# A change to a kernel

A Trainium2 kernel in Tile. Each change is traced through the code before it is run; then its result is given, and at the end why.

## The inputs

From the reference program:

~~~python
kernel_name = 'mk_cond_resid_d4_seqx_r4_20ee24'
~~~

The reference program's inputs, by name, type and shape:

~~~text
x: float32 [4, 512, 512]
cond_2048: float32 [4, 512]
L0_cond_W_emb: float32 [512, 1024]
L0_cond_b_emb: float32 [1024]
L0_cond_g_norm: float32 [512]
L0_cond_W_qkv: float32 [512, 1536]
L0_cond_g_q: float32 [32]
L0_cond_g_k: float32 [32]
L0_cond_W_out: float32 [512, 512]
L1_cond_W_ih: float32 [512, 1536]
L1_cond_W_hh: float32 [512, 1536]
L1_cond_b_ih: float32 [1536]
L1_cond_b_hh: float32 [1536]
L3_cond_b: float32 [512]
~~~

## The kernel

This version passes the check below. Parts that the changes do not touch are left out, as marked.

~~~python
from contextlib import ExitStack
import concourse.bass as bass
import concourse.tile as tile
from concourse import mybir
from concourse.masks import make_identity
F16 = mybir.dt.float16
F32 = mybir.dt.float32
I32 = mybir.dt.int32
AF = mybir.ActivationFunctionType
ALU = mybir.AluOpType
AX = mybir.AxisListType
ENG = mybir.EngineType
B, T, D, H = 4, 512, 512, 16
P = 128
NB = T // 32
EPS = 1e-6
WS = 256.0
IWS = 1.0 / WS
KS_SCALE = 32.0
PE_SLOT = 1550
SC_ = 225
SLOT0, NS0 = 1900, 40
OFF2 = 120
WARM = 384
GI_T = 2
PR0 = {k: (-180, 2) for k in ("LK", "S", "TP", "AV")}
PR0["RL"] = (-140, 0)
PR = dict(LX=(86, 0), XH=(-226, 0), Q=(-27, 0), R=(-389, 0), ON=(-294, 0),
          TO=(-110, 0), WO=(-65, 0), GI=(-82, 0), C1=(130, 0),
          TX=(130, 0), LK=(159, 1.1), S=(4, 4.8), TP=(52, 4.7), AV=(115, 2.6))
PR1 = dict(PR, ON=(305, 0), TO=(-313, 0), WO=(-28, 0), GI=(-131, 0),
           LK=(128, 0.3), S=(67, 5.1), TP=(100, 6.1), AV=(-432, 6.6))
COLS = {SC_: 384, 680: 256, 137: 64, 150: 128, 330: 128, 140: 256, 111: 256, 123: 256}
INS = {SC_: 16, 137: 16, 680: 8, 330: 16, 111: 4}
PE_INS, PART, INS0, NS1 = 76, 750, 110, 64
DVE_B, ACT_B, POOL_B = 1130, 1900, 3300
class Task:
    def __init__(self, name, deps=(), chunks=(), stages=(), acq=(), rel=(), settle=0, stage_lag=None, after=(), prio=0):
        self.name, self.deps, self.chunks, self.stages = name, list(deps), list(chunks), list(stages)
        self.acq, self.rel, self.settle = list(acq), list(rel), settle
        self.after = list(after)
        self.prio = prio
        self.ci = 0
        self.si = 0
        self.started = False
        self.pe_step = None
        self.next_stage = None
        self.done = None
        self.stage_lag = stage_lag or [1] * len(self.stages)
class Queue:
    def __init__(self, caps):
        self.free = dict(caps)
        self.pending = []
        self.step = 0
    def add(self, tasks):
        self.pending = sorted(self.pending + list(tasks), key=lambda t: t.prio)
    def _ready(self, t):
        return (all(d.done is not None and d.done <= self.step for d in t.deps)
                and all(d.started for d in t.after))
    def _start(self, t):
        if t.started:
            return True
        if not self._ready(t):
            return False
        need = {}
        for tag in t.acq:
            need[tag] = need.get(tag, 0) + 1
        if any(self.free[tag] < n for tag, n in need.items()):
            return False
        for tag in t.acq:
            self.free[tag] -= 1
        t.started = True
        return True
    def _finish_chunks(self, t):
        t.pe_step = self.step
        t.next_stage = self.step + (t.stage_lag[0] if t.stages else 0)
        if not t.stages:
            self._complete(t)
    def _complete(self, t):
        t.done = self.step + t.settle
        for tag in t.rel:
            self.free[tag] += 1
    def head(self, budget):
        left = dict(budget)
        for t in self.pending:
            if t.done is not None:
                continue
            if not t.chunks and not t.started and self._start(t):
                t.pe_step = self.step
                t.next_stage = self.step
                if not t.stages:
                    self._complete(t)
                    continue
            if t.started and t.ci >= len(t.chunks) and t.si < len(t.stages) and t.next_stage <= self.step:
                ops = t.stages[t.si]
                cost = {}
                for e, c, _ in ops:
                    cost[e] = cost.get(e, 0) + c
                if all(left.get(e, 1e9) >= c or left.get(e) == budget.get(e) for e, c in cost.items()):
# ... lines 100 to 103 left out
                    t.si += 1
                    if t.si == len(t.stages):
                        self._complete(t)
                    else:
                        t.next_stage = self.step + t.stage_lag[t.si]
        self.pending = [t for t in self.pending if t.done is None]
    def pe(self, budget, ins=1e9, parts=(1e9,)):
        left = budget
        self.cols = 0
        for part in parts:
            for t in self.pending:
                if t.done is not None or t.ci >= len(t.chunks):
                    continue
                if not self._start(t):
                    continue
                turn = part if t.name[0] in "GWQ" else 1e9
                while t.ci < len(t.chunks):
                    c, fn = t.chunks[t.ci]
                    if c > min(left, turn) or INS.get(c, 2) > ins:
                        break
                    fn()
                    left -= c
                    turn -= c
                    ins -= INS.get(c, 2)
                    self.cols += COLS.get(c, 512)
                    t.ci += 1
                if t.ci == len(t.chunks):
                    self._finish_chunks(t)
        self.pending = [t for t in self.pending if t.done is None]
        return budget - left
    def flush(self, until, budget=1e9, fill=None, hook={}):
        n = 0
        while not all(t.done is not None and t.done <= self.step for t in until):
            self.head({})
            used = self.pe(budget)
            if fill:
                fill(used)
            self.step += 1
            n += 1
            if n in hook:
                hook[n]()
            assert n < 10000, [t.name for t in until if t.done is None]
def body(ctx, tc, x, cond, W_emb, b_emb, g_norm, W_qkv, g_q, g_k, W_out, W_ih, W_hh, b_ih, b_hh, L3_b, out):
    nc = tc.nc
    PS = bass.MemoryType.PSUM
    cst = ctx.enter_context(tc.tile_pool(name="cst", bufs=1))
    drm = ctx.enter_context(tc.tile_pool(name="drm", bufs=1, space=bass.MemoryType.DRAM))
    pg = ctx.enter_context(tc.tile_pool(name="pg", bufs=1, space=PS))
    pb = ctx.enter_context(tc.tile_pool(name="pb", bufs=1, space=PS))
    X = pg.tile([P, 256], F32, name="X")
    NN = cst.tile([P, 16, 4], F32, name="N")
    Yb = pg.tile([P, 512], F32, name="Y")
    Y, idle = Yb[:, 0:128], Yb[:, 128:512]
    def pm(name):
        return pb.tile([P, 512], F32, name=name, tag="m", bufs=2)
    ident = cst.tile([P, P], F32, name="ident")
    make_identity(nc, ident)
    wsI = cst.tile([P, P], F32, name="wsI")
    nc.vector.tensor_scalar(wsI, ident, WS, 1.0, ALU.mult, ALU.mult)
    bones = cst.tile([P, 32], F32, name="bones")
    nc.vector.memset(bones, 0.0)
    nc.vector.tensor_reduce(bones[:, 0:4], ident.rearrange("p (q s) -> p q s", q=4), AX.X, ALU.add)
    def rowmask(n, sel):
        m = cst.tile([P, 1], F32, name=n)
        nc.vector.tensor_reduce(m, sel(ident.rearrange("p (q b s) -> p q b s", q=4, b=8)), AX.XY, ALU.add)
        return m
    mr = mz = rowmask("mr", lambda v: v[:, :, 0, :])
    mh, mn = rowmask("mh", lambda v: v[:, :, 0:4, 1]), rowmask("mn", lambda v: v[:, :, 0:4, 3])
    rows = cst.tile([34, P], F32, name="rows")
    VT = cst.tile([P, 34], F32, name="VT")
    gnT, beT, l3T = VT[:, 0:4], VT[:, 4:12], VT[:, 12:16]
    condT = VT[:, 16:32].rearrange("p (b j) -> p j b", j=4)
    gkk = cst.tile([P, 1], F32, name="gkk")
    def load_rows():
# ... lines 178 to 184 left out
        pvt = pm("pvt")
        nc.tensor.transpose(pvt[:, 0:34], rows, ident[0:34, 0:34])
        nc.vector.tensor_copy(VT, pvt[:, 0:34])
        nc.vector.tensor_tensor(gkk, VT[:, 32:33], VT[:, 33:34], ALU.mult)
        nc.vector.tensor_scalar(gkk, gkk, float(32.0 ** -0.5) * KS_SCALE, 1.0, ALU.mult, ALU.mult)
    AC = cst.tile([P, 4, 4], F32, name="AC")
    SC = cst.tile([P, 4, 4], F32, name="SC")
    RS = cst.tile([P, NB], F32, name="RS")
    Whi = cst.tile([P, 4, 3, D], F16, name="Whi")
    Wlo = cst.tile([P, 4, 3, D], F16, name="Wlo")
    V = cst.tile([P, 16, D], F32, name="V")
    KH = cst.tile([P, 4, B, T], F16, name="KH")
    KL = cst.tile([P, 4, B, T], F16, name="KL")
    CB = cst.tile([P, 3, P], F32, name="CB")
    zz = cst.tile([P, 512], F16, name="zz")
    ZT = [cst.tile([P, 2, 16, 4], F32, name=f"ZT{i}") for i in range(2)]
    D0 = [cst.tile([P, 16, 2], F32, name=f"D0{i}") for i in range(2)]
    BX = [cst.tile([P, 4, 2, 4], F16, name=f"BX{i}") for i in range(2)]
    BY = [cst.tile([P, 4, 4, 4], F16, name=f"BY{i}") for i in range(2)]
    for i in range(2):
        nc.gpsimd.memset(ZT[i], 1.0)
        nc.gpsimd.memset(ZT[i][:, :, :, 0:1], 0.0)
        nc.gpsimd.memset(D0[i], 0.0)
    nc.gpsimd.memset(zz, 0.0)
    def clear(n=1):
        for _ in range(n):
            nc.tensor.matmul(X, zz[:, 0:128], zz[:, 0:256], start=True, stop=True, skip_group_check=True)
    def keep_warm(n, to=None):
        for _ in range(n):
            nc.tensor.matmul(idle if to is None else to, zz[:, 0:128], zz[:, 0:384], start=to is not None, stop=True, skip_group_check=True)
    nc.tensor.matmul(Yb, zz[:, 0:128], zz, start=True, stop=True, skip_group_check=True)
    clear()
    XD = [drm.tile([P, 2, 4, B, P], F16, name=f"XD{k}") for k in range(4)]
    WD = {n: drm.tile([P, 2, 4, D], F16, name=f"WD{n}") for n in ("o", "q", "r", "z", "n")}
    GD = [drm.tile([4, B, 32, 3, P], F32, name=f"GD{i}") for i in range(NB)]
    def rsqrt_ops(dst, v, n, pool, e):
        y = pool.tile([P, n], F32, name="nw_y", tag=f"nwy{n}", bufs=2)
# ... lines 222 to 224 left out
        vh = pool.tile([P, n], F32, name="nw_v", tag=f"nwv{n}", bufs=2)
        e.tensor_scalar(vh, v, -0.5, 1.0, ALU.mult, ALU.mult)
        yield 1
        for it in range(3):
            t = pool.tile([P, n], F32, name="nw_t", tag=f"nwt{n}", bufs=2)
            e.tensor_tensor(t, y, y, ALU.mult)
            yield 1
            t2 = pool.tile([P, n], F32, name="nw_u", tag=f"nwu{n}", bufs=2)
            e.tensor_tensor(t2, t, vh, ALU.mult)
            yield 1
            o = dst if it == 2 else pool.tile([P, n], F32, name="nw_y", tag=f"nwy{n}", bufs=2)
            if e is nc.vector:
                e.scalar_tensor_tensor(o, t2, 1.5, y, ALU.add, ALU.mult)
            else:
                t3 = pool.tile([P, n], F32, name="nw_w", tag=f"nww{n}", bufs=2)
                e.tensor_scalar(t3, t2, 1.0, 1.5, ALU.mult, ALU.add)
                e.tensor_tensor(o, t3, y, ALU.mult)
            y = o
            yield 1
    def rsqrt(*a):
        for _ in rsqrt_ops(*a):
            pass
    EARLY = ("rt", "qh", "ql", "sq", "rv", "rq", "mx", "nb", "ls", "rqs", "nrq")
    ear = ctx.enter_context(tc.tile_pool(name="ear", bufs=1))
    def at(name, shape, dt=F32, bufs=1, tag=None):
        return (ear if name in EARLY else att).tile(shape, dt, name=name, tag=tag or name, bufs=bufs)
    def x_rows(i):
        return x[:, 32 * i:32 * i + 32, :]
    def load_x(i):
        xb = at("xb", [P, D], bufs=3)
        nc.sync.dma_start(xb, x_rows(i))
        return xb
    def transpose4(dst, src, js=range(4)):
        for j in js:
            nc.tensor.transpose(dst[:, 128 * j:128 * j + 128], src[:, 128 * j:128 * j + 128], ident)
    def ab(t):
        return t.rearrange("p j b -> p (j b)").unsqueeze(2).to_broadcast([P, 16, 32])
    def lt(name, shape, dt=F32, bufs=1, tag=None):
        return lat.tile(shape, dt, name=name, tag=tag or name, bufs=bufs)
    WR = {}
    def load_w(n):
        WR[n] = lt(f"WR{n}", [P, 2, 4, D], F16)
        nc.sync.dma_start(WR[n], WD[n])
    X1, XN_, XT_ = {}, {}, {}
    last = dict(S=[], TP=[], R=[])
    mid = {}
    q_ = Queue(dict(m=2, s=3, O=1, P=4, PT=4, xb=3, xhl=1, QS=3, q=1, o=1, gi=1, x1=3, L=3))
    def block_tasks(i):
        first, pre_q = i == 0, i < 2
        tl = []
        s = {}
        def add(name, h=0, **k):
            pr = (PR0, PR1)[i] if i < 2 else PR
            p, dp = pr[name[:2] if name[:2] in pr else name[0]]
            t = Task(name, prio=100 * i + p + dp * h + (OFF2 if i == 2 and p < 0 else 0), **k)
            tl.append(t)
            return t
        def ldx():
            s["xb"] = load_x(i)
        def ldxh(n):
            def f():
                if n == 0:
                    XN_[i // 4] = at("xhl", [P, 2, 4, B, P], F16)
                nc.sync.dma_start(XN_[i // 4][:, n // 4, n % 4], XD[i // 4][:, n // 4, n % 4])
            return f
        if not first:
            LX = add(f"LX{i}", acq=[] if pre_q else ["xb"], stages=[[("DMA", 0, ldx)]], settle=3)
        if i == 2 or (i > 2 and i % 4 == 0):
            XT_[i // 4] = add(f"XH{i}", deps=[XT_[i // 4 - 1]] if i > 2 else [], acq=["xhl"], stages=[[("DMA", 0, ldxh(n))] for n in range(8)], settle=4)
        def turn(dst, src, tag="m"):
            def piece(j):
                def f():
                    if j == 0:
                        s[dst] = pb.tile([P, 512], F32, name="pt_", tag=tag, bufs=2)
                    transpose4(s[dst], s[src], (j,))
                return f
            return [(150, piece(j)) for j in range(4)]
        MMS = [(a, w, k) for a, w in ((0, 0), (1, 0), (0, 1)) for k in range(4)]
        def qch(j, part):
            def f():
                if j == 0 and part == 0:
                    s["pq"] = pm("pq")
                for n in range(2 * part, 2 * part + 2):
                        a, wi, k = MMS[n]
                        xa = s[("xh", "xl")[a]] if pre_q else XN_[i // 4][:, a]
                        xa = xa[:, k, :, 32 * (i % 4):32 * (i % 4) + 32]
                        o = s["pq"][:, 128 * j:128 * j + 128].rearrange("p (b t) -> p b t", b=4)
                        nc.tensor.matmul(o, (s["wq"] if pre_q else WR["q"])[:, wi, k, 128 * j:128 * j + 128], xa, start=(n == 0), stop=(n == 11))
            return f
        def qs0():
            s["qh"] = at("qh", [P, 4, P], F16, bufs=3)
            s["sq"] = at("sq", [P, 4, P])
            f4 = s["pq"].rearrange("p (j t) -> p j t", j=4)
            nc.scalar.activation(s["qh"], f4, AF.Copy, scale=IWS)
            nc.scalar.activation(s["sq"], f4, AF.Square, scale=IWS)
        def qs1():
            s["ql"] = at("ql", [P, 4, P], F16, bufs=3)
            f4 = s["pq"].rearrange("p (j t) -> p j t", j=4)
            nc.vector.scalar_tensor_tensor(s["ql"], f4, IWS, s["qh"], ALU.mult, ALU.subtract)
        if not pre_q:
            Q = add(f"Q{i}", deps=[XT_[i // 4]] + last["R"], after=mid.get(i - 2, []), acq=["m", "q", "QS"], chunks=[(140, qch(j, u)) for j in range(4) for u in range(6)],
                    stages=[[("ACT", 960, qs0)], [("DVE", 600, qs1)]], rel=["m"] + (["xhl"] if i % 4 == 3 else []))
        def rch():
            s["pr"] = pm("pr")
            for b in range(B):
                nc.tensor.matmul(s["pr"][32 * b:32 * b + 32, 0:128].rearrange("p (j t) -> p j t", j=4), bones,
                                 s["sq"][:, :, 32 * b:32 * b + 32], start=True, stop=True, skip_group_check=True)
        def rs0():
# ... lines 333 to 341 left out
            if not pre_q:
                s["nw"] = rsqrt_ops(rq, v, 16, ear, nc.gpsimd)
                for _ in range(6):
                    next(s["nw"])
        def rs2():
            for _ in s["nw"]:
                pass
            rs1()
        def rs1():
            rq = s["rs"][0]
            s["rqs"] = at("rqs", [P, 16], bufs=3)
            nc.gpsimd.tensor_scalar(s["rqs"], rq, 1.0 / KS_SCALE, 1.0, ALU.mult, ALU.mult)
            s["nrq"] = at("nrq", [P, 16], bufs=3)
            nc.gpsimd.tensor_scalar(s["nrq"], rq, -1.0 / KS_SCALE, 1.0, ALU.mult, ALU.mult)
        if pre_q:
            R = Task(f"R{i}")
# ... lines 358 to 360 left out
        else:
            R = add(f"R{i}", deps=[Q], acq=["m", "L"], chunks=[(330, rch)], stages=[[("DVE", 410, rs0), ("Pool", 1300, lambda: None)], [("Pool", 2000, rs2)]], rel=["m", "q"], settle=1)
        last["R"] = [R]
        s["ks"], s["PX"], s["PT"] = {}, {}, {}
        STask = {}
# ... lines 366 to 368 left out
        def sch(j, q, u):
            def f():
                if u == 0:
                    for r in (q, q + 1):
                        s[("s", j, r)] = pb.tile([P, 512], F32, name="ps", tag="s", bufs=3)
                x_, k_ = (("qh", KH), ("qh", KL), ("ql", KH))[u]
                for b in range(B):
                    for r in (q, q + 1):
                        R_ = slice(32 * r, 32 * r + 32)
                        nc.tensor.matmul(s[("s", j, r)][32 * b:32 * b + 32, :], s[x_][R_, j, 32 * b:32 * b + 32], k_[R_, j, b, :],
                                         start=(u == 0), stop=(u == 2), skip_group_check=True)
            return f
        def smax(j, q):
            def f():
                h = 4 * j + q
                nc.vector.tensor_reduce(s["mx"][:, h:h + 1], s[("s", j, q)], AX.X, ALU.max)
                (nc.vector if first else nc.gpsimd).tensor_tensor(s["nb"][:, h:h + 1], s["mx"][:, h:h + 1], s["nrq"][:, h:h + 1], ALU.mult)
            return f
        def sexp(j, q):
            def f():
                h = 4 * j + q
                pe_ = at("PX", [P, D], bufs=4)
                s["PX"][h] = pe_
                nc.scalar.activation(pe_, s[("s", j, q)], AF.Exp, bias=s["nb"][:, h:h + 1], scale=s["rqs"][:, h:h + 1],
                                     accum_out=s["ls"][:, h:h + 1])
            return f
        def tpch(h, ps=False):
            def piece(j):
                def f():
                    if j == 0:
                        s[("pt", h)] = pb.tile([P, 512], F32, name="ptp", tag="s" if ps else "m", bufs=3 if ps else 2)
                    transpose4(s[("pt", h)], s["PX"][h], (j,))
                return f
            return [(150, piece(j)) for j in range(4)]
        def tps(h):
            def f():
                s["PT"][h] = at("PT", [P, 4, P], bufs=4)
                pt_ = s["PT"][h].rearrange("p k t -> p (k t)")
                if first and h % 2:
                    nc.vector.tensor_copy(pt_, s[("pt", h)])
                else:
                    nc.scalar.activation(pt_, s[("pt", h)], AF.Copy)
            return f
        def avch(h, kt):
            def f():
                if h == 0 and kt == 0:
                    s["po"] = pb.tile([P, 512], F32, name="po", tag="O", bufs=1)
                for b in range(B):
                    nc.tensor.matmul(s["po"][32 * b:32 * b + 32, 32 * h:32 * h + 32],
                                     s["PT"][h][:, kt, 32 * b:32 * b + 32], V[:, 4 * b + kt, 32 * h:32 * h + 32],
                                     start=(kt == 0), stop=(kt == 3), skip_group_check=True)
            return f
        for j in range(4):
            for q in range(4):
                h = 4 * j + q
                if q % 2 == 0:
                    SP = add(f"SP{i}.{h}", h, deps=[R], acq=["s", "s", "P", "P"], after=last["S"], chunks=[(SC_, sch(j, q, u)) for u in range(3)], settle=1)
                    last["S"] = [SP]
                STask[h] = add(f"S{i}.{h}", h, deps=[SP],
                               stages=[[("DVE", 600, smax(j, q)), ("Pool", 150, lambda: None)], [("ACT", 720, sexp(j, q))]],
                               rel=["s"], settle=int(first))
                TPs[h] = add(f"TP{i}.{h}", h, deps=[STask[h]], after=last["TP"], acq=["m", "PT"], chunks=tpch(h),
                             stages=[[("ACT", 490, tps(h))]], rel=["m", "P"], settle=int(first))
                last["TP"] = [TPs[h]]
                if i and h == 14:
                    mid[i] = [TPs[h]]
                dep = [TPs[h]] + ([prev_av] if prev_av else [])
                AVs[h] = add(f"AV{i}.{h}", h, deps=dep, chunks=[(137, avch(h, kt)) for kt in range(4)],
                             acq=["O"] if h == 0 else [], rel=["PT"])
                prev_av = AVs[h]
        def recip():
            s["rl"] = at("rl", [P, 16])
            nc.vector.reciprocal(s["rl"], s["ls"])
        def on():
            recip()
            rl = s["rl"]
            s["o"] = at("o", [P, D])
            nc.vector.tensor_tensor(s["o"].rearrange("p (h d) -> p h d", h=16), s["po"].rearrange("p (h d) -> p h d", h=16),
                                    rl.unsqueeze(2).to_broadcast([P, 16, 32]), ALU.mult)
        def tos():
            s["oh"] = at("oh", [P, 4, P], F16, tag="x1h")
            s["ol"] = at("ol", [P, 4, P], F16, tag="x1l")
            of = s["oh"].rearrange("p j t -> p (j t)")
            nc.scalar.activation(of, s["pto"], AF.Copy)
        def tos1():
            nc.vector.tensor_tensor(s["ol"].rearrange("p j t -> p (j t)"), s["pto"], s["oh"].rearrange("p j t -> p (j t)"), ALU.subtract)
        def resid(dst, j, start):
            J = slice(128 * j, 128 * j + 128)
            nc.tensor.matmul(dst[:, J], s["xb"][:, J], wsI, start=start, stop=False)
            nc.tensor.matmul(dst[:, J], s["o"][:, J], wsI, start=False, stop=False)
        def woch(j, part):
            def f():
                if j == 0 and part < 0:
                    s["pw"] = pm("pw")
                if part < 0:
                    resid(s["pw"], j, True)
                for n in range(max(2 * part, 0), 2 * part + 2):
                        a, wi, k = MMS[n]
                        xa = ("oh", "ol")[a]
                        nc.tensor.matmul(s["pw"][:, 128 * j:128 * j + 128], WR["o"][:, wi, k, 128 * j:128 * j + 128],
                                         s[xa][:, k, :], start=False, stop=(n == 11))
            return f
        def wos():
            X1[i] = lt("x1", [P, D], bufs=3)
            s["x1h"] = at("x1h", [P, 4, P], F16)
            nc.scalar.activation(s["x1h"].rearrange("p j t -> p (j t)"), s["pw"], AF.Copy, scale=IWS)
            nc.scalar.activation(X1[i], s["pw"], AF.Copy, scale=IWS)
        def wos1():
            s["x1l"] = at("x1l", [P, 4, P], F16)
            nc.vector.scalar_tensor_tensor(s["x1l"].rearrange("p j t -> p (j t)"), s["pw"], IWS,
                                           s["x1h"].rearrange("p j t -> p (j t)"), ALU.mult, ALU.subtract)
        def chain():
            ON = add(f"ON{i}", deps=[AVs[15]], acq=["o"], stages=[[("DVE", 800, on)]], stage_lag=[1], rel=["O", "QS", "L"])
            TO = add(f"TO{i}", deps=[ON], acq=["m"], chunks=turn("pto", "o"), stages=[[("ACT", 480, tos)], [("DVE", 600, tos1)]], rel=["m"], settle=1)
            WO = add(f"WO{i}", deps=[TO, LX], acq=["m", "x1"], chunks=[(680 if u < 0 else 111, woch(j, u)) for j in range(4) for u in range(-1, 6)],
                     stages=[[("ACT", 960, wos)], [("DVE", 600, wos1)]], rel=["m", "xb", "o"], settle=1)
            gis = []
            for g, n in enumerate("rzn"):
                def gch(g, n, part):
                    def f():
                        if part == 0:
                            s["pgi" + n] = pm("pgi")
                        c = slice(256 * (part // 12), 256 * (part // 12) + 256)
                        a, wi, k = MMS[part % 12]
                        nc.tensor.matmul(s["pgi" + n][:, c], s[("x1h", "x1l")[a]][:, k, :], WR[n][:, wi, k, c],
                                         start=(part % 12 == 0), stop=(part % 12 == 11))
                    return f
                def gst(g, n):
                    def f():
                        gs = at("gs", [P, 4, P])
                        pj = "p (j q s) -> p q j s"
                        nc.scalar.activation(gs.rearrange("p q (j s) -> p q j s", j=4), s["pgi" + n].rearrange(pj, j=4, q=4), AF.Copy)
                        nc.sync.dma_start(GD[i][:, :, :, g, :].rearrange("q b t c -> (b t) q c"), gs)
                    return f
                gis.append(add(f"GI{i}{n}", deps=[WO], acq=["m", "gi"], chunks=[(123, gch(g, n, p)) for p in range(24)],
                               stages=[[("ACT", 480, gst(g, n))]], rel=["m", "gi"], settle=1))
        if first:
            add("RL0", deps=[STask[15]], stages=[[("DVE", 170, recip)]])
        else:
            chain()
        if not pre_q:
            return tl
        def qall(w, XHL):
            def f():
                s["wq"], (s["xh"], s["xl"]) = w, XHL[0]
                for j in range(4):
                    for u in range(6):
                        qch(j, u)()
            return f
        def qst():
            qs0()
            qs1()
        def tail(nx, ahead):
            J = [slice(128 * j, 128 * j + 128) for j in range(4)]
            s["xb"] = load_x(i)
            for n in "orzn":
                load_w(n)
            load_w("q")
            rl = s["rl"]
            o = s["o"] = at("o", [P, D])
            pto, pw = pm("pto"), pm("pw")
            ohl = at("ohl", [P, 2, 4, P], F16, tag="xhl")
            oh, ol = ohl[:, 0], ohl[:, 1]
            for j in range(4):
# ... lines 533 to 535 left out
            for j in range(4):
                nc.tensor.transpose(pto[:, J[j]], o[:, J[j]], ident)
            p4 = pto.rearrange("p (j t) -> p j t", j=4)
            nc.scalar.activation(oh, p4, AF.Copy)
            nc.vector.tensor_tensor(ol, p4, oh, ALU.subtract)
# ... lines 541 to 545 left out
            q_.flush(ahead)
            X1[i] = lt("x1", [P, D], bufs=3)
            xh, xl = at("x1h", [P, 4, P], F16), at("x1l", [P, 4, P], F16)
            def wo(j):
                resid(pw, j, True)
                for n, (a, wi, k) in enumerate(MMS[:4] + MMS[8:] + MMS[4:8]):
                    nc.tensor.matmul(pw[:, J[j]], WR["o"][:, wi, k, J[j]], (oh, ol)[a][:, k, :], start=False, stop=(n == 11))
            def x1(j):
                nc.scalar.activation(xh[:, j], pw[:, J[j]], AF.Copy, scale=IWS)
                nc.vector.scalar_tensor_tensor(xl[:, j], pw[:, J[j]], IWS, xh[:, j], ALU.mult, ALU.subtract)
                nc.scalar.activation(X1[i][:, J[j]], pw[:, J[j]], AF.Copy, scale=IWS)
            pg = {}
            def gik(k):
                for n in "rzn":
                    if k == 0:
                        pg[n] = pm("pgn") if n == "n" else pb.tile([P, 512], F32, name="pgi" + n, tag="s", bufs=3)
                    for m, (xa, wi) in enumerate(((xh, 0), (xl, 0), (xh, 1))):
                        nc.tensor.matmul(pg[n], xa[:, k, :], WR[n][:, wi, k, :], start=(k == 0 and m == 0), stop=(k == 3 and m == 2))
            def av(h):
                for kt in range(4):
                    nx["av"](h, kt)()
            wo(0)
            x1(0)
            av(0)
            wo(1)
            x1(1)
            av(1)
            wo(2)
            av(2)
            gik(0)
            x1(2)
            wo(3)
            gik(1)
            x1(3)
            gik(2)
            gik(3)
# ... lines 582 to 591 left out
            for tag in ("QS", "L", "xb"):
                q_.free[tag] += 1
            q_.free["x1"] -= 1
            q_.free["P"] += 3
            for n in range(3):
                for t in nx["heads"][n]:
                    t.started, t.done, t.ci = True, q_.step, len(t.chunks)
            return gs
        return dict(tasks=tl, q=qall, qs=qst, r=rch, rs=rs0, rsn=lambda: rsqrt_ops(*s["rs"], 16, ear, nc.vector),
                    rs1=rs1, tail=tail if first else None, tp=tpch, tps=tps, av=avch, heads=[(TPs[h], AVs[h]) for h in range(16)])
    bts = [block_tasks(0), block_tasks(1)]
    need = {i: bts[i]["tasks"] for i in range(2)}
    with ExitStack() as pre_ctx:
        pre = pre_ctx.enter_context(tc.tile_pool(name="pre", bufs=1))
        pre_ctx.enter_context(tc.manual_schedule(engines={ENG.PE, ENG.DVE, ENG.Activation, ENG.Pool, ENG.SP}))
        def pt(name, shape, dt=F32, bufs=1, tag=None):
            return pre.tile(shape, dt, name=name, tag=tag or name, bufs=bufs)
        def stage(src):
            w = pt("wst", [P, 2, D], bufs=5)
            nc.sync.dma_start(w, src)
            return w
        def rows_k(w, c0, k):
            return w[128 * k:128 * k + 128, c0:c0 + 1024].rearrange("p (g c) -> p g c", g=2)
        def rows_2k(w, c0, m):
            return w[256 * m:256 * m + 256, c0:c0 + 512].rearrange("(k p) c -> p k c", p=P)
        XS = {}
        def load_xp(i):
            XS[i] = pt("xp", [P, D], bufs=8)
            nc.sync.dma_start(XS[i], x_rows(i))
        for i in range(4):
            load_xp(i)
        WE = [V[:, 2 * k:2 * k + 2, :] for k in range(4)]
# ... lines 624 to 627 left out
        def scale_shift():
            pss = pb.tile([P, 512], F32, name="pss", tag="O", bufs=1)
            nc.tensor.matmul(pss[:, 0:256], zz[:, 0:128], zz[:, 0:256], start=True, stop=True, skip_group_check=True)
            for k in range(4):
                for u in range(4):
                    nc.tensor.matmul(pss[32 * u:32 * u + 4, 0:256], condT[:, k, :],
                                     WE[k][:, u // 2, 256 * (u % 2):256 * (u % 2) + 256],
                                     start=False, stop=(k == 3), skip_group_check=True)
            sr = pt("junk", [P, D])[:, 0:256]
            nc.vector.tensor_copy(sr, pss[:, 0:256])
            pst = pb.tile([P, 512], F32, name="pst", tag="O", bufs=1)
            for v in range(2):
                nc.tensor.transpose(pst[:, 128 * v:128 * v + 128], sr[:, 128 * v:128 * v + 128], ident)
            ss = pt("ss", [P, 8, 4])
            nc.vector.tensor_tensor(ss.rearrange("p (u v) b -> p u v b", u=4),
# ... lines 643 to 648 left out
        def x_sq(kt, c):
            if c == 0:
                sq_[kt] = pt("ssq", [P, 4], bufs=2)
            junk = pt("junk", [P, D])
            nc.scalar.activation(junk, XS[4 * kt + c], AF.Square, accum_out=sq_[kt][:, c:c + 1])
        gens = []
        def run_gens(n=100):
            for _ in range(n):
                for ge in list(gens):
                    if next(ge, 0) == 0:
                        gens.remove(ge)
        def x_newton(kt):
            v = pt("ssv", [P, 4], bufs=2)
            nc.vector.tensor_scalar(v, sq_[kt], 1.0 / D, EPS, ALU.mult, ALU.add)
            gens.append(rsqrt_ops(RS[:, 4 * kt:4 * kt + 4], v, 4, pre, nc.vector))
        YS, PY, XN, XHL = {}, {}, {}, {}
        def x_y(i):
            YS[i] = XS[i]
            nc.scalar.activation(YS[i], XS[i], AF.Copy, scale=RS[:, i:i + 1])
        def x_t(i, tag=None):
            PY[i] = pb.tile([P, 512], F32, name="py", tag=tag, bufs=3 if tag == "s" else 1) if tag else pm("py")
            transpose4(PY[i], YS[i])
        def x_n(i, e):
            kt = i // 4
            if i % 4 == 0:
                XHL[kt] = (pt("XH", [P, 4, B, P], F16, bufs=2), pt("XL", [P, 4, B, P], F16, bufs=2))
            XN[i] = pt("xnp", [P, D], bufs=4)
            xn = XN[i].rearrange("p (a t) -> p a t", t=32)
            nc.vector.tensor_tensor(xn, PY[i].rearrange("p (a t) -> p a t", t=32), ab(AC), ALU.mult)
            if e:
                x_s(i, e)
        def x_s(i, e):
            xn = XN[i].rearrange("p (a t) -> p a t", t=32)
            e.tensor_tensor(xn, xn, ab(SC), ALU.add)
        def x_hl(i, e):
            kt, c = i // 4, i % 4
            xm4 = XN[i].rearrange("p (j b t) -> p j b t", j=4, b=4)
            XH, XL = XHL[kt]
            nc.scalar.activation(XH[:, :, :, 32 * c:32 * c + 32], xm4, AF.Copy)
            e.tensor_tensor(XL[:, :, :, 32 * c:32 * c + 32], xm4, XH[:, :, :, 32 * c:32 * c + 32], ALU.subtract)
        def x_store(kt):
            for a in range(2):
                nc.sync.dma_start(XD[kt][:, a], XHL[kt][a])
# ... lines 692 to 697 left out
        WKV = pt("WKV", [P, 2, 4, 2, D], F16)
        for i in range(4, 8):
            load_xp(i)
        def kv_split(k):
            nc.scalar.activation(WKV[:, 0, k], W4[k], AF.Copy, scale=WS)
            nc.vector.scalar_tensor_tensor(WKV[:, 1, k], W4[k], WS, WKV[:, 0, k], ALU.mult, ALU.subtract)
        for c in range(4):
            x_y(c)
        kv_split(0)
        kv_split(1)
        for c in range(4):
            x_t(c, "s" if c > 1 else None)
        clear(6)
        scale_shift()
        for c in range(4):
            x_n(c, None)
        for c in (0, 2, 1, 3):
            x_s(c, nc.gpsimd if c < 2 else nc.vector)
        for c in (0, 2, 1, 3):
            x_hl(c, nc.gpsimd if c < 2 else nc.vector)
        kv_split(2)
        kv_split(3)
        clear(12)
        def half(n, src, c0, m):
            def f(w):
                if n == "q":
                    o = wq[:, :, 2 * m:2 * m + 2]
                else:
                    o = pt("wsp", [P, 2, 2, D], F16, bufs=2)
                nc.scalar.activation(o[:, 0], w, AF.Copy, scale=WS)
                nc.vector.scalar_tensor_tensor(o[:, 1], w, WS, o[:, 0], ALU.mult, ALU.subtract)
                if n == "q":
                    return [(WD[n][:, :, 2 * m + k, :], o[:, :, k]) for k in range(2)]
                return [(WD[n][:, :, 2 * m:2 * m + 2, :], o)]
            return rows_2k(src, c0, m), f
        def ih(gates, k, scale):
            def f(w):
                o = pt("wsp", [P, 2, 2, D], F16, bufs=2)
                nc.scalar.activation(o[:, 0], w, AF.Copy, scale=scale)
                nc.vector.scalar_tensor_tensor(o[:, 1], w, scale, o[:, 0], ALU.mult, ALU.subtract)
                if len(gates) == 2:
                    return [(WD[g][:, :, k, :], o[:, :, u, :]) for u, g in enumerate(gates)]
                return [(WD[gates][:, :, 2 * k:2 * k + 2, :], o)]
            return (rows_k(W_ih, 0, k) if len(gates) == 2 else rows_2k(W_ih, 1024, k)), f
        def hh(g, k):
            def f(w):
                ks = slice(k, k + 1) if g == 0 else slice(2 * k, 2 * k + 2)
                gs = slice(0, 2) if g == 0 else slice(2, 3)
                hi, lo = (v[:, ks, gs].rearrange("p k g c -> p (k g) c") for v in (Whi, Wlo))
                nc.scalar.activation(hi, w, AF.Copy, scale=WS)
                nc.vector.scalar_tensor_tensor(lo, w, WS, hi, ALU.mult, ALU.subtract)
                return []
            return (rows_k(W_hh, 0, k) if g == 0 else rows_2k(W_hh, 1024, k)), f
        def gate_bias(g):
            def f(w):
                for qq in range(4):
                    r = slice(32 * qq, 32 * qq + 32)
                    c = CB[r, (0, 1, 2)[g], :]
                    v = [w[r, u].rearrange("p (j q s) -> p q j s", j=4, q=4)[:, qq] for u in range(2)]
                    c4, s4 = c.rearrange("p (j s) -> p j s", j=4), pt("cbs", [P, P])[r, :]
                    m = (mr, mz, mn)[g][r]
                    e = nc.gpsimd
                    e.tensor_tensor(s4.rearrange("p (j s) -> p j s", j=4), v[0], v[1], ALU.add)
                    if g == 2:
                        e.tensor_tensor(s4.rearrange("p (j s) -> p j s", j=4), s4.rearrange("p (j s) -> p j s", j=4), v[0], ALU.add)
                    e.tensor_scalar(s4, s4, m, WS, ALU.mult, ALU.mult)
                    if g == 2:
                        h4 = pt("cbh", [P, P])[r, :]
                        e.tensor_scalar(h4.rearrange("p (j s) -> p j s", j=4), v[1], mh[r], WS, ALU.mult, ALU.mult)
                        e.tensor_tensor(s4, s4, h4, ALU.add)
                    if g == 1 and False:
                        e.tensor_tensor(c, c, s4, ALU.add)
                    else:
                        e.tensor_scalar(c, s4, 1.0, 1.0, ALU.mult, ALU.mult)
                return []
# ... lines 773 to 777 left out
        def later_load(n):
            src = later[n][0]
            if not isinstance(src, int):
                return stage(src)
            w = pt("wst", [P, 2, D], bufs=5)
            for u, srcv in enumerate((b_ih, b_hh)):
                nc.sync.dma_start(w[:, u], srcv[512 * src:512 * src + 512].unsqueeze(0).to_broadcast([P, 512]))
            return w
# ... lines 786 to 788 left out
        def proj(v, kt, b):
            p = pb.tile([P, 512], F32, name="pkv", tag="s", bufs=3)
            XH, XL = XHL[kt]
            n = 0
            for k in range(4):
                for (xa, wi) in ((XH, 0), (XL, 0), (XH, 1)):
                    nc.tensor.matmul(p, xa[:, k, b, :], WKV[:, wi, k, v, :], start=(n == 0), stop=(n == 11))
                    n += 1
            return p
        def k_evac(p, kt, b):
            def f():
                if b == 0:
                    KV4[kt] = pt("kv4", [P, 4, 16], bufs=2)
                kr = pt("Kr", [P, D], bufs=7)
                KV4[kt, b] = kr
                nc.scalar.activation(kr, p, AF.Copy, scale=IWS)
                sk = pt("sk", [P, D], bufs=2)
                nc.scalar.activation(sk, p, AF.Square, scale=IWS)
                KV4[kt, b, "s"] = sk
            return f
        def k_red(kt, b):
            def f():
                nc.vector.tensor_reduce(KV4[kt][:, b], KV4[kt, b, "s"].rearrange("p (h d) -> p h d", h=16), AX.X, ALU.add)
            return f
        def k_newton(kt):
            def f():
                kw = pt("kw", [P, 64], bufs=1)
                nc.vector.tensor_scalar(kw, KV4[kt].rearrange("p b h -> p (b h)"), 1.0 / 32, EPS, ALU.mult, ALU.add)
                rk = pt("rk", [P, 64], bufs=2)
                gens.append(rsqrt_ops(rk, kw, 64, pre, nc.vector))
                KV4[kt, "r"] = rk
            return f
        def k_norm(kt, b):
            def f():
                kn = pt("kn", [P, D], bufs=2)
                KV4[kt, b, "n"] = kn
                nc.vector.tensor_tensor(kn.rearrange("p (h d) -> p h d", h=16),
                                        KV4[kt, b].rearrange("p (h d) -> p h d", h=16),
                                        KV4[kt, "r"][:, 16 * b:16 * b + 16].unsqueeze(2).to_broadcast([P, 16, 32]), ALU.mult)
            return f
        def k_t(kt, b):
            def f():
                KV4[kt, b, "t"] = pm("pkt")
                transpose4(KV4[kt, b, "t"], KV4[kt, b, "n"])
            return f
        def k_out(kt, b):
            def f():
                p3 = KV4[kt, b, "t"].rearrange("p (j t) -> p j t", j=4)
                c = slice(128 * kt, 128 * kt + 128)
                nc.scalar.activation(KH[:, :, b, c], p3, AF.Copy, scale=gkk)
                nc.vector.scalar_tensor_tensor(KL[:, :, b, c], p3, gkk, KH[:, :, b, c], ALU.mult, ALU.subtract)
            return f
        def v_evac(p, kt, b):
            def f():
                nc.scalar.activation(V[:, 4 * b + kt, :], p, AF.Copy, scale=IWS)
            return f
        def on(d, g, *fs):
            d[g].extend(fs)
        on(vec, 3, lambda: x_store(0))
        ORDER = [(v, kt, b) for kts in ((0,), (1,), (2, 3)) for v in range(2) for kt in kts for b in range(4)]
        KPOS = (0, 8, 16, 20)
        for kt in range(4):
            g0 = KPOS[kt]
            if kt > 0:
# ... lines 853 to 859 left out
                for c in range(4):
                    on(vec, h0 + 1 + c, lambda i=i0 + c: x_y(i))
                    on(tr, h0 + 2 + c, lambda i=i0 + c: x_t(i, "O"))
                    on(vec, h0 + 3 + c, lambda i=i0 + c: x_n(i, nc.gpsimd))
                    on(vec, h0 + 4 + c, lambda i=i0 + c: x_hl(i, nc.gpsimd))
                on(vec, h0 + 8, lambda kt=kt: x_store(kt))
            for b in range(4):
# ... lines 867 to 882 left out
        LW, ST = {}, {}
        slots = [g for g in range(2, 32) if g not in (5, 6, 13, 14, 21, 22, 25, 26)]
        for n in range(len(later)):
            def comp(n=n):
                ST[n] = later[n][1](LW[n])
            def store(n=n):
                for dst, o in ST[n]:
                    nc.sync.dma_start(dst, o)
            def load(n=n):
                LW[n] = later_load(n)
# ... lines 893 to 909 left out
    att = ctx.enter_context(tc.tile_pool(name="att", bufs=1, reuse_waits="tile"))
    lat = ctx.enter_context(tc.tile_pool(name="lat", bufs=1, reuse_waits="tile"))
    def scan_constants():
        for g in G:
            for u in range(4):
                nc.gpsimd.tensor_scalar(g[:, u], CB, 1.0, 1.0, ALU.mult, ALU.mult)
        nc.gpsimd.memset(x2b[0][:, :, 0:6], 0.0)
        for v, c in ((sel, slice(4, 8)), (selY, slice(2, 16, 4))):
            nc.gpsimd.memset(v, 0.0)
            nc.gpsimd.tensor_scalar(v[:, :, c], ident.rearrange("p (b t) -> p t b", b=4)[:, 0:2, :], 1.0, 1.0,
                                    ALU.mult, ALU.mult)
    sel, selY = lt("sel", [P, 2, 8]), lt("selY", [P, 2, 16])
    G = [lt(f"G{i}", [P, 4, 3, P]) for i in range(2)]
    x2b = [lt(f"x2b{i}", [P, 16, 38]) for i in range(2)]
    VC, VU, VM = lt("VC", [P, 4, 7]), lt("VU", [P, 4, 4]), lt("VM", [P, 4, 4])
    with tc.manual_schedule(engines={ENG.PE, ENG.DVE, ENG.Activation, ENG.Pool, ENG.SP}):
        ahead = [t for t in need[1] if t.name in ("SP1.0", "S1.0", "S1.1", "SP1.2", "S1.2")]
        late = [t for t in need[1] if t.name == "S1.3"]
# ... lines 928 to 935 left out
    wk = ctx.enter_context(tc.tile_pool(name="wk", bufs=3))
    def load_g(c):
        g, i, t0_ = G[c % 2], c // 8, 4 * (c % 8)
        for qq in range(4):
            nc.sync.dma_start(g[32 * qq + 4:32 * qq + 8, :, 0:2, :], GD[i][qq, :, t0_:t0_ + 4, 0:2, :])
            nc.sync.dma_start(g[32 * qq + 2:32 * qq + 18:4, :, 2, :], GD[i][qq, :, t0_:t0_ + 4, 2, :])
    f = lambda a: a.rearrange("p a k -> p (a k)")
    def seed_first(t, y):
        for qq in range(4 - 4 * y):
            r = 32 * qq
            nc.tensor.matmul(X[r:r + 32, :], ident[:, r:r + 32], CB[:, 0:2].rearrange("p g c -> p (g c)"), start=True, stop=True, skip_group_check=True)
        for qq in range(4 - 4 * y):
            r = 32 * qq
            for g, n in enumerate("rz"):
                nc.tensor.matmul(X[r:r + 8, 128 * g:128 * g + 128], sel[:, t],
                                 gs0[n][:, qq, :], start=False, stop=True, skip_group_check=True)
        for qq in range(4 * y):
            r = 32 * qq
            nc.tensor.matmul(Y[r:r + 32, :], ident[:, r:r + 32], CB[:, 2], start=True, stop=True, skip_group_check=True)
        for qq in range(4 * y):
            r = 32 * qq
            nc.tensor.matmul(Y[r:r + 16, :], selY[:, t], gs0["n"][:, qq, :], start=False, stop=True,
                             skip_group_check=True)
    def seedX(t):
        nc.scalar.activation(X.rearrange("p (g c) -> p g c", g=2), G[(t // 4) % 2][:, t % 4, 0:2, :], AF.Copy)
    def seedY(t):
        nc.scalar.activation(Y, G[(t // 4) % 2][:, t % 4, 2, :], AF.Copy)
    def prep(A, HS, t):
        Bx, By = BX[t % 2], BY[t % 2].rearrange("p k b s -> p (k b) s")
        h4, a4 = (v[:, :, 1].rearrange("p (k b) -> p k b", k=4) for v in (HS, A))
        two = lambda v: v[:, :, 1].unsqueeze(2).to_broadcast([P, 16, 2])
        nc.vector.tensor_tensor(Bx[:, :, 0], h4, a4, ALU.subtract)
        nc.gpsimd.tensor_tensor(By[:, :, 1:3], two(HS), two(A), ALU.subtract)
        nc.scalar.activation(Bx[:, :, 1], a4, AF.Copy)
        nc.scalar.activation(By[:, :, 0:4:3], two(A), AF.Copy)
        HH = wk.tile([P, 16], F32, name="HH", tag="HH")
        nc.gpsimd.tensor_scalar(HH, HS[:, :, 1], 0.5, 1.0, ALU.mult, ALU.mult)
        return Bx, BY[t % 2], HH
    def taps_():
        e = nc.gpsimd
        e.tensor_scalar(VU, condT, 1.0, 1.0, ALU.mult, ALU.mult)
        e.tensor_scalar(VU[:, :, 3], condT[:, :, 3], 1.0, 1.0, ALU.mult, ALU.add)
        e.memset(VC, 0.0)
        for k in range(4):
            e.tensor_tensor(VM, VU, VU[:, :, k:k + 1].to_broadcast([P, 4, 4]), ALU.mult)
            e.tensor_tensor(VC[:, :, k:k + 4], VC[:, :, k:k + 4], VM, ALU.add)
    def conv_tasks(i):
        s = {}
        a = x2b[i % 2]
        def f1(jp):
            if jp == 0:
                s["x4"] = lt("x4", [P, D])
            for j in (2 * jp, 2 * jp + 1):
                nc.scalar.activation(s["x4"][:, 128 * j:128 * j + 128].rearrange("p (b t) -> p b t", b=4), a[:, 4 * j:4 * j + 4, 0:32],
                                     AF.Identity, scale=VC[:, j, 0:1], bias=l3T[:, j:j + 1])
        def tap(k, jp, js=None):
            def g():
                x4 = s["x4"].rearrange("p (a t) -> p a t", t=32)
                for j in js or (2 * jp, 2 * jp + 1):
                    J = slice(4 * j, 4 * j + 4)
                    nc.vector.scalar_tensor_tensor(x4[:, J, :], a[:, J, k:k + 32], VC[:, j, k:k + 1], x4[:, J, :], ALU.mult, ALU.add)
            return g
        def tap_p(k, j):
            def g():
                tm = lt("tm", [P, 4, 32], bufs=2)
                o = s["x4"].rearrange("p (a t) -> p a t", t=32)[:, 4 * j:4 * j + 4, :]
                nc.gpsimd.tensor_scalar(tm, a[:, 4 * j:4 * j + 4, k:k + 32], VC[:, j, k:k + 1], 1.0, ALU.mult, ALU.mult)
                nc.gpsimd.tensor_tensor(o, tm, o, ALU.add)
            return g
        C1 = Task(f"C1{i}", prio=100 * i + PR["C1"][0],
                  stages=[[("ACT", 700, lambda jp=jp: f1(jp))] for jp in range(2)] + ([
                      [("Pool", 900, tap_p(k, j))] for k in range(1, 7) for j in range(4)] if i < NB - 1 else [
                      [("Pool", 900, tap_p(k, 3)), ("DVE", 526, tap(k, 0)), ("DVE", 300, tap(k, 1, (2,)))] for k in range(1, 7)]),
                  acq=["cv"], rel=["x1"])
        def toc(j):
            def f():
                if j == 0:
                    s["px4"] = pm("px4")
                transpose4(s["px4"], s["x4"], (j,))
            return f
        def tos():
            ob = lt("ob", [P, D], tag="x4")
            nc.scalar.activation(ob, s["px4"], AF.Copy)
            nc.sync.dma_start(out[:, 32 * i:32 * i + 32, :], ob)
        TX = Task(f"TX{i}", prio=100 * i + PR["TX"][0], deps=[C1], acq=["m"], chunks=[(150, toc(j)) for j in range(4)], stages=[[("ACT", 480, tos)]], rel=["m", "cv"])
        return [C1, TX]
    q_.free["cv"] = 1
    CT = {}
    load_g(0)
    HS = wk.tile([P, 16, 2], F32, name="HS", tag="HS")
    nc.vector.memset(HS, 0.0)
    nc.vector.tensor_copy(HS[:, :, 1].rearrange("p (j b) -> p j b", j=4), condT)
    A = wk.tile([P, 16, 2], F16, name="A", tag="A")
    nc.vector.tensor_copy(A, HS)
    with tc.manual_schedule(engines={ENG.PE, ENG.DVE, ENG.Activation, ENG.Pool, ENG.SP}):
# ... lines 1031 to 1033 left out
        for t in range(T):
# ... lines 1035 to 1049 left out
            elif due and due % 8:
                load_g(due)
                due = None
            q_.head(dict(DVE=DVE_B, ACT=ACT_B, Pool=POOL_B))
            def mm(dst, lhs, M, W, k, cols):
                for qq in range(4):
                    nc.tensor.matmul(dst[32 * qq:32 * qq + M, :], lhs, W[:, k, cols].rearrange("p g (j q s) -> p q g j s", j=4, q=4)[:, qq], start=False, stop=True,
                                     skip_group_check=True)
            for k in range(4):
                mm(X, A[:, 4 * k:4 * k + 4, 1], 4, Wlo, k, slice(0, 2))
            for k in range(4):
                mm(X, Bx[:, k].rearrange("p s b -> p (s b)"), 8, Whi, k, slice(0, 2))
# ... lines 1062 to 1067 left out
            TX = wk.tile([P, 8, 32], F32, name="TX", tag="TX", bufs=1)
            nc.vector.transpose(TX.rearrange("p a r -> p (a r)"), X)
            S = wk.tile([P, 64], F32, name="S", tag="S", bufs=1)[:, 0:32]
# ... lines 1071 to 1075 left out
            D1 = wk.tile([P, 16, 2], F32, name="D1", tag="D1")
            An = wk.tile([P, 16, 2], F16, name="A", tag="A")
            HSn = wk.tile([P, 16, 2], F32, name="HS", tag="HS")
            TY = wk.tile([P, 2, 4, 4, 4], F32, name="TY", tag="TY", bufs=2)
# ... lines 1080 to 1092 left out
            A, HS = An, HSn
# ... lines 1094 to 1102 left out
_INS = ["x", "cond_2048", "L0_cond_W_emb", "L0_cond_b_emb", "L0_cond_g_norm", "L0_cond_W_qkv", "L0_cond_g_q",
        "L0_cond_g_k", "L0_cond_W_out", "L1_cond_W_ih", "L1_cond_W_hh", "L1_cond_b_ih", "L1_cond_b_hh", "L3_cond_b"]
def kernel(**inputs):
# ... lines 1106 to 1110 left out
    args = [nc.dram_tensor(f"in_{n}_dram", a.shape, mybir.dt.from_np(a.dtype), kind="ExternalInput").ap()
            for n, a in arrays.items()]
    args.append(nc.dram_tensor("out_0_dram", (B, T, D), F32, kind="ExternalOutput").ap())
# ... lines 1114 to 1121 left out
~~~

## The check

Each version is built for the chip and then run in the instruction-level simulator with its race detector on. The run must end, and the outputs must be finite and agree with the reference within bounds. A version can fail by a data race, a semaphore race, a deadlock, NaN or inf, wrong values, a read of memory that it has not written, or a refusal by the build. The simulator fills memory that was never written with NaN and refuses most reads of bytes that still belong to an earlier tile. Tile gives a tile its slot at its first write; tiles of one tag take their slots in the order in which the code first writes them, while other ready work may be reordered; a deadlock over slots is found when the kernel is built. The race detector takes semaphore waits and drains, with what follows from them, as order. Queue order serves between TensorE's matmuls and transposes, except in the row-tile case below; on another engine it does not order a compute instruction's write after an earlier compute instruction's read, whatever the distance. It also counts as data races, when nothing orders them, two engines on one PSUM bank and 32-partition quadrant, reads included; two matmuls from different row tiles of one tiling mode into one bank and quadrant; and two Pool instructions in which different Q7 cores both read or both write the same 16 partitions, the cores being counted from each operand's start partition. A wait on an engine's compute instruction covers its earlier compute instructions. Most reads of SBUF or PSUM bytes last written under another tensor's name are refused, padding included.

## Change 1, to the kernel above

~~~diff
--- before.py
+++ after.py
@@ -30,8 +30,8 @@
           TX=(130, 0), LK=(159, 1.1), S=(4, 4.8), TP=(52, 4.7), AV=(115, 2.6))
 PR1 = dict(PR, ON=(305, 0), TO=(-313, 0), WO=(-28, 0), GI=(-131, 0),
            LK=(128, 0.3), S=(67, 5.1), TP=(100, 6.1), AV=(-432, 6.6))
-COLS = {SC_: 384, 680: 256, 137: 64, 150: 128, 330: 128, 140: 256, 111: 256, 123: 256}
-INS = {SC_: 16, 137: 16, 680: 8, 330: 16, 111: 4}
+COLS = {SC_: 384, 340: 256, 137: 64, 150: 128, 330: 128, 140: 256, 111: 256, 123: 256}
+INS = {SC_: 16, 137: 16, 340: 4, 330: 16, 111: 4}
 PE_INS, PART, INS0, NS1 = 76, 750, 110, 64
 DVE_B, ACT_B, POOL_B = 1130, 1900, 3300
 class Task:
@@ -266,7 +266,7 @@
         WR[n] = lt(f"WR{n}", [P, 2, 4, D], F16)
         nc.sync.dma_start(WR[n], WD[n])
     X1, XN_, XT_ = {}, {}, {}
-    last = dict(S=[], TP=[], R=[])
+    last = dict(S=[], TP=[], R=[], GI=[])
     mid = {}
     q_ = Queue(dict(m=2, s=3, O=1, P=4, PT=4, xb=3, xhl=1, QS=3, q=1, o=1, gi=1, x1=3, L=3))
     def block_tasks(i):
@@ -455,7 +455,6 @@
         def resid(dst, j, start):
             J = slice(128 * j, 128 * j + 128)
             nc.tensor.matmul(dst[:, J], s["xb"][:, J], wsI, start=start, stop=False)
-            nc.tensor.matmul(dst[:, J], s["o"][:, J], wsI, start=False, stop=False)
         def woch(j, part):
             def f():
                 if j == 0 and part < 0:
@@ -479,8 +478,8 @@
                                            s["x1h"].rearrange("p j t -> p (j t)"), ALU.mult, ALU.subtract)
         def chain():
             ON = add(f"ON{i}", deps=[AVs[15]], acq=["o"], stages=[[("DVE", 800, on)]], stage_lag=[1], rel=["O", "QS", "L"])
-            TO = add(f"TO{i}", deps=[ON], acq=["m"], chunks=turn("pto", "o"), stages=[[("ACT", 480, tos)], [("DVE", 600, tos1)]], rel=["m"], settle=1)
-            WO = add(f"WO{i}", deps=[TO, LX], acq=["m", "x1"], chunks=[(680 if u < 0 else 111, woch(j, u)) for j in range(4) for u in range(-1, 6)],
+            TO = add(f"TO{i}", deps=[ON] + last["GI"], acq=["m"], chunks=turn("pto", "o"), stages=[[("ACT", 480, tos)], [("DVE", 600, tos1)]], rel=["m"], settle=1)
+            WO = add(f"WO{i}", deps=[TO, LX], acq=["m", "x1"], chunks=[(340 if u < 0 else 111, woch(j, u)) for j in range(4) for u in range(-1, 6)],
                      stages=[[("ACT", 960, wos)], [("DVE", 600, wos1)]], rel=["m", "xb", "o"], settle=1)
             gis = []
             for g, n in enumerate("rzn"):
@@ -502,6 +501,7 @@
                     return f
                 gis.append(add(f"GI{i}{n}", deps=[WO], acq=["m", "gi"], chunks=[(123, gch(g, n, p)) for p in range(24)],
                                stages=[[("ACT", 480, gst(g, n))]], rel=["m", "gi"], settle=1))
+            last["GI"] = gis[2:]
         if first:
             add("RL0", deps=[STask[15]], stages=[[("DVE", 170, recip)]])
         else:
@@ -724,6 +724,10 @@
                     o = wq[:, :, 2 * m:2 * m + 2]
                 else:
                     o = pt("wsp", [P, 2, 2, D], F16, bufs=2)
+                if n == "o":
+                    for k in range(2):
+                        J = slice(128 * (2 * m + k), 128 * (2 * m + k) + 128)
+                        nc.gpsimd.tensor_tensor(w[:, k, J], w[:, k, J], ident, ALU.add)
                 nc.scalar.activation(o[:, 0], w, AF.Copy, scale=WS)
                 nc.vector.scalar_tensor_tensor(o[:, 1], w, WS, o[:, 0], ALU.mult, ALU.subtract)
                 if n == "q":
~~~

### Trace

**Step 1. The hunks, in order.**
- `COLS`/`INS`: key 680 becomes 340 (256 columns; 4 instructions instead of 8). Python-side budget tables only.
- `last` gains `GI=[]`.
- `resid` loses `nc.tensor.matmul(dst[:, J], s["o"][:, J], wsI, ...)`. PSUM tag `m`, SBUF tile `o`, `wsI`.
- `chain`: `TO` gets `deps=[ON] + last["GI"]`; `WO` chunks for `u < 0` cost 340.
- After the gates: `last["GI"] = gis[2:]`.
- `half`: for `n == "o"`, two `nc.gpsimd.tensor_tensor` adds of `ident` into `w[:, k, J]`, tag `wst`, in place.

**Step 2. Is the algebra kept?** The old sum in `pw` was 256·x + 256·o + o·(256·W). The new one is 256·x + o·(256·(W+I)), the same provided that the added block is the diagonal. `rows_2k` gives `w[p, k, c] = W[256m + 128k + p, c]` with `c0` subtracted from the column. The diagonal is at c = 128(2m+k) + p. The code uses `J = slice(128 * (2 * m + k), ...)`:
- m=0, k=0: rows 0–127, columns 0–127.
- m=0, k=1: rows 128–255, columns 128–255.
- m=1, k=1: rows 384–511, columns 384–511.

These all match `ident`, [128, 128], for `c0 = 0`. The call list `later` falls in omitted lines 773–777. `half` serves `q` and one other name, while `ih` fills `WD[g]` for the gates, so the remaining name of `WD` is `o`. A 512-wide W_out with a 512-column slice leaves only `c0 = 0`.

**Step 3. Do both users of `resid` get the folded weight?** `woch` uses `WR["o"][:, wi, k, ...]`, and `wo(j)` in `tail` uses the same tile. `WR["o"]` is loaded from `WD["o"]`, which `half` writes through `(WD[n][:, :, 2 * m:2 * m + 2, :], o)`. The add comes before both reads of `w`, so hi and lo are both taken from W+I. Block 0 and later blocks agree, and no path keeps the old weight while losing the matmul.

**Step 4. Does fp16 hold 256·(1+w)?** The diagonal is near 256, far below the fp16 maximum. Between 256 and 512 the fp16 step is 0.25, so hi is off by at most 0.125. `lo` takes that remainder with a step of at most 2^-14, which is about 2^-22 relative to 256. `MMS` has (0,0), (1,0), (0,1), and omits lo·lo. That term is about 2^-12·o times 2^-11, near 2^-23 of o. The residual o now passes through `oh + ol`, about 22 bits when normal. For o near 0.05, `ol` is near 1e-5 and the subnormal spacing is 6e-8, so an absolute error of about 3e-8 remains. This is in line with how the kernel's other fp16 hi/lo products are split.

**Step 5. Accumulation flags.** In the first trip, j=0, u=-1, `s["pw"] = pm("pw")` and one fp32 matmul is issued with `start=True, stop=False`. For part=-1 the inner range is `range(0, 0)`, empty. Parts 0 to 5 give n = 0..11, all `start=False`, with `stop` at 11. At j=1 the start matmul clears the written-bits of the whole bank. The Trainium skill's PSUM page says that only the bits go, not the data, and columns 0–127 are already complete. j=3 is the same. The deleted matmul carried neither start nor stop, so the group still opens and closes correctly. In `tail` the order of `MMS` is permuted but `n` is enumerated, so the last still has `stop`.

**Step 6. Are the new Pool adds legal and ordered?** Operands are fp32 SBUF, [128,128], all starting at partition 0; no PSUM is involved. Who writes the bytes? `stage` or `later_load` writes `w` whole by DMA, and `make_identity` writes `ident` at the start. The output is exactly the first input, element for element. k=0 and k=1 touch different columns and each core keeps its own 16 partitions, so no cross-core overlap arises. Next come ACT's `o[:, 0]` read and DVE's read of `w`. Tile records Pool's write and makes both wait; the manual schedule fixes the order, not the semaphores. The later reuse of the `wst` slot follows these accessors in program order, as `comp(n)` already preceded the slot's next load. Each Pool wait looks back at an earlier DMA, so no cycle forms.

**Step 7. Slots of `x1h` and `x1l`, one buffer each.** Could `TO{i}` write `oh` into the slot while `GI{i-1}` still has unissued reads of `x1h`? `oh` is `tag="x1h"`. Now `TO{i}` must see `GI{i-1}n` done. Does n finish last? All three acquire `gi`, capacity 1, and sit in pending in the order r, z, n with one priority (stable sort). In one `pe` pass nothing with `m` or `gi` is released, so r starts first, then z, then n. When n is done, r and z have completed and released. This edge closes the hazard instead of opening one.

**Step 8. Can the new edge stall the queue?** `TO{i}` acquires `m` only in `_start`, after `_ready`, so it holds no `m` while waiting. `ON{i}` holds `o`, which `GI{i-1}` does not need. `GI{i-1}` needs `WO{i-1}`, `m` and `gi`; all are reached without `TO{i}`. For i=1, `last["GI"]` is empty because block 0 takes the `RL0` branch. For i=2 it is `[GI1n]`, a real task in block 1's list. For i=15 it is GI14's n. The graph stays acyclic. `head` is partly omitted, so its exact budget lines are not judged.

**Step 9. Costs.** A 340 chunk fits `PART = 750` and INS 4 fits 76; neither key is looked up elsewhere in printed code. `COLS[340]` of 256 affects only the count of filler columns. Different packing shifts instructions in the emitted order, but Tile derives waits from that order.

**Step 10. Lifetime of `o`.** Its last reader becomes the `TO` transposes. The queue frees `o` at the end of `WO`, later than needed, so `ON{i+1}` cannot take it early. `wsI` still serves x.

**Step 11. Weighing.** No fault was found. The riskiest new access is the in-place Pool add on `w`, closed by its place before `nc.scalar.activation(o[:, 0], w, ...)` with Tile's tracked dependency. Residual doubt lies in omitted main-loop lines that consume the shifted schedule. The forecast is a pass.

Verdict before the run: it passes the check (chance of passing: 85 in 100).

### Result

The version passed the check. It also gave the right result on a Trainium2 chip.

## Why change 1 passed

A near version deadlocked:

~~~text
DeadlockException: Deadlock detected!
Tile oh_55535 (needed by I-55537, InstActivation from kernel.py::452) is waiting for a slot of tag 'x1h' of pool 'att' (bufs=1); all of that tag's slots are held by x1h_54486.
If the tiles on a line above must be live at the same time, raise bufs= for their tag or give some of them another tag.
  line 1117, in kernel: with tile.TileContext(nc) as tc:
~~~

From that version to this one:

~~~diff
--- before.py
+++ after.py
@@ -267,5 +267,5 @@
         nc.sync.dma_start(WR[n], WD[n])
     X1, XN_, XT_ = {}, {}, {}
-    last = dict(S=[], TP=[], R=[])
+    last = dict(S=[], TP=[], R=[], GI=[])
     mid = {}
     q_ = Queue(dict(m=2, s=3, O=1, P=4, PT=4, xb=3, xhl=1, QS=3, q=1, o=1, gi=1, x1=3, L=3))
@@ -479,5 +479,5 @@
         def chain():
             ON = add(f"ON{i}", deps=[AVs[15]], acq=["o"], stages=[[("DVE", 800, on)]], stage_lag=[1], rel=["O", "QS", "L"])
-            TO = add(f"TO{i}", deps=[ON], acq=["m"], chunks=turn("pto", "o"), stages=[[("ACT", 480, tos)], [("DVE", 600, tos1)]], rel=["m"], settle=1)
+            TO = add(f"TO{i}", deps=[ON] + last["GI"], acq=["m"], chunks=turn("pto", "o"), stages=[[("ACT", 480, tos)], [("DVE", 600, tos1)]], rel=["m"], settle=1)
             WO = add(f"WO{i}", deps=[TO, LX], acq=["m", "x1"], chunks=[(340 if u < 0 else 111, woch(j, u)) for j in range(4) for u in range(-1, 6)],
                      stages=[[("ACT", 960, wos)], [("DVE", 600, wos1)]], rel=["m", "xb", "o"], settle=1)
@@ -502,4 +502,5 @@
                 gis.append(add(f"GI{i}{n}", deps=[WO], acq=["m", "gi"], chunks=[(123, gch(g, n, p)) for p in range(24)],
                                stages=[[("ACT", 480, gst(g, n))]], rel=["m", "gi"], settle=1))
+            last["GI"] = gis[2:]
         if first:
             add("RL0", deps=[STask[15]], stages=[[("DVE", 170, recip)]])
~~~

The fragile place is the single `x1h` slot: `oh` in `tos` takes it by `tag="x1h"`, and block i-1's `s["x1h"]` lives in it until the last `gch` matmul has read it. If `tos` is emitted while some of those matmuls are still unissued, `oh` waits for the slot. With each engine's order fixed by `manual_schedule`, work written behind it must release that slot, so the build finds a cycle.

The near version lacked only the `GI` edge. Its message fits: `oh_55535`, needed by an InstActivation, waits for `x1h`, "held by x1h_54486". Counted from the diff's line numbers, line 452 is `nc.scalar.activation(of, s["pto"], AF.Copy)`, the blocked write; the block and the unissued readers are not named.

Here `deps=[ON] + last["GI"]` keeps `TO` from starting until `GI{i-1}n` is done. The n gate is last because `gi=1` and equal priorities start r, z, n in order. The same edge covers `x1l`.

The kernel before the change also lacked the edge; only its emitted order protected it, likely shifted when the 680 chunk became 340 (not run separately). The `W_out` fold is exact algebra: block 128(2m+k) gets `ident`, before both reads of `w`. The deciding rule comes from the code and the message: one slot, held until all its readers are done.

The trace in hindsight. Step 7 decided it: it asked whether `TO{i}` could write `oh` over unread `x1h`, and showed that the edge to `GI{i-1}n` suffices. Step 8 rightly found no cycle in the new edge.

Step 11 ranked the Pool add on `w` as riskiest; the near run shows that the `x1h` slot was. Step 9 noted the shifted order but spoke only of waits, though the order of slot use is what deadlocked.

Steps 2, 6 and 8 leaned on left-out lines: the `later` list, the slot loads and `head`. The pass settles for the simulator, and the chip run for the chip, that the fold, its precision and the shifted schedule hold.

To carry over. When a change alters task costs in a hand-scheduled queue, check each tag with `bufs=1` shared by two tiles: an explicit dependency or a queue resource of capacity 1 (like `gi`), not the old emission order, should put the earlier tile's last reader before the later tile's first write, unless `bufs=` is raised or one tile gets another tag.
